# Redistribution of weight-magnitude passes over the attention phases, reordering of early second-layer weight loads, and placement of the last chunk's transposes

A Trainium2 kernel in raw Bass for eight cores, reviewed for correctness before it was run.

## The reference

~~~python
import numpy as np
import jax
import jax.numpy as jnp
def _softmax(x, axis=-1):
    return jax.nn.softmax(x, axis=axis)
def _gelu(x):
    return jax.nn.gelu(x, approximate=True)
def _silu(x):
    return jax.nn.silu(x)
def _sigmoid(x):
    return jax.nn.sigmoid(x)
def _layernorm(x, axis=-1, eps=1e-5):
    m = jnp.mean(x, axis=axis, keepdims=True)
    v = jnp.var(x, axis=axis, keepdims=True)
    return (x - m) / jnp.sqrt(v + eps)
def _scatter_add(tgt, idx, src, axis=0):
    return tgt.at[idx].add(src)
def _segment_sum(src, seg, n):
    return jax.ops.segment_sum(src, seg, n)
kernel_name = 'mk_seq_postln_d1_jaxref_2048_ff2b0a'
def setup_inputs(seed: int = 0):
    np.random.seed(seed)
    _w = jnp.asarray
    def _L0_attn_setup():
        import jax, jax.numpy as jnp
        import numpy as np
        H = 16
        KVH = 4
        D = 128
        HID = 2048
        EPS = 1e-06
        GROUPS = H // KVH
        def elu_plus_one(x):
            return jax.nn.elu(x) + 1.0
        def _repeat_kv(x, b, s):
            x = x.reshape(b, s, KVH, 1, D)
            x = jnp.broadcast_to(x, (b, s, KVH, GROUPS, D))
            return x.reshape(b, s, H * D)
        def _split_heads(x, b, s, nh):
            return x.reshape(b, s, nh, D).transpose(0, 2, 1, 3)
        key = jax.random.key(seed)
        ks = jax.random.split(key, 8)
        s = 0.02
        return {'hidden_states': jax.random.normal(ks[0], (2, 4096, HID), jnp.float32), 'Wq': jax.random.normal(ks[1], (H * D, HID), jnp.float32) * s, 'bq': jnp.zeros((H * D,), jnp.float32), 'Wk': jax.random.normal(ks[2], (KVH * D, HID), jnp.float32) * s, 'bk': jnp.zeros((KVH * D,), jnp.float32), 'Wv': jax.random.normal(ks[3], (KVH * D, HID), jnp.float32) * s, 'bv': jnp.zeros((KVH * D,), jnp.float32), 'Wo': jax.random.normal(ks[4], (HID, H * D), jnp.float32) * s}
    _L0_attn_in = _L0_attn_setup()
    def _L0_ffn_setup():
        import jax, jax.numpy as jnp
        import numpy as np
        D_MODEL = 2048
        D_FF = 8192
        def absmean_quant(w):
            scale = jnp.mean(jnp.abs(w))
            mask = (jnp.abs(w) >= scale * 0.7).astype(w.dtype)
            return jnp.sign(w) * mask
        key = jax.random.key(seed)
        k_x, k_w1, k_w2 = jax.random.split(key, 3)
        x = jax.random.normal(k_x, (4, 4096, D_MODEL), dtype=jnp.float32)
        w1 = jax.random.normal(k_w1, (D_FF, D_MODEL), dtype=jnp.float32)
        b1 = jnp.zeros((D_FF,), dtype=jnp.float32)
        w2 = jax.random.normal(k_w2, (D_MODEL, D_FF), dtype=jnp.float32)
        b2 = jnp.zeros((D_MODEL,), dtype=jnp.float32)
        return {'x': x, 'w1': w1, 'b1': b1, 'w2': w2, 'b2': b2}
    _L0_ffn_in = _L0_ffn_setup()
    _d = {
        "L0_attn_hidden_states": _L0_attn_in["hidden_states"],
        "L0_attn_Wq": _L0_attn_in["Wq"],
        "L0_attn_bq": _L0_attn_in["bq"],
        "L0_attn_Wk": _L0_attn_in["Wk"],
        "L0_attn_bk": _L0_attn_in["bk"],
        "L0_attn_Wv": _L0_attn_in["Wv"],
        "L0_attn_bv": _L0_attn_in["bv"],
        "L0_attn_Wo": _L0_attn_in["Wo"],
        "L0_ffn_w1": _L0_ffn_in["w1"],
        "L0_ffn_b1": _L0_ffn_in["b1"],
        "L0_ffn_w2": _L0_ffn_in["w2"],
        "L0_ffn_b2": _L0_ffn_in["b2"],
    }
    _x0 = _d["L0_attn_hidden_states"]
    _d["L0_attn_hidden_states"] = jax.random.normal(jax.random.fold_in(jax.random.key(seed), 1), (4, 4096, 2048), dtype=_x0.dtype)
    del _x0
    return _d
def reference(L0_attn_hidden_states, L0_attn_Wq, L0_attn_bq, L0_attn_Wk, L0_attn_bk, L0_attn_Wv, L0_attn_bv, L0_attn_Wo, L0_ffn_w1, L0_ffn_b1, L0_ffn_w2, L0_ffn_b2):
    def _L0_attn_ref(hidden_states, Wq, bq, Wk, bk, Wv, bv, Wo):
        import jax, jax.numpy as jnp
        import numpy as np
        H = 16
        KVH = 4
        D = 128
        HID = 2048
        EPS = 1e-06
        GROUPS = H // KVH
        def elu_plus_one(x):
            return jax.nn.elu(x) + 1.0
        def _repeat_kv(x, b, s):
            x = x.reshape(b, s, KVH, 1, D)
            x = jnp.broadcast_to(x, (b, s, KVH, GROUPS, D))
            return x.reshape(b, s, H * D)
        def _split_heads(x, b, s, nh):
            return x.reshape(b, s, nh, D).transpose(0, 2, 1, 3)
        b, s, _ = hidden_states.shape
        q = hidden_states @ Wq.T + bq
        k = hidden_states @ Wk.T + bk
        v = hidden_states @ Wv.T + bv
        k = _repeat_kv(k, b, s)
        v = _repeat_kv(v, b, s)
        q = _split_heads(q, b, s, H)
        k = _split_heads(k, b, s, H)
        v = _split_heads(v, b, s, H)
        sq = elu_plus_one(q)
        sk = elu_plus_one(k)
        kv = jnp.einsum('bhsd,bhse->bhde', sk, v)
        qkv = jnp.einsum('bhsd,bhde->bhse', sq, kv)
        k_sum = sk.sum(axis=2)
        norm = jnp.einsum('bhsd,bhd->bhs', sq, k_sum)
        attn = qkv / (norm[..., None] + EPS)
        attn = attn.transpose(0, 2, 1, 3).reshape(b, s, H * D)
        return attn @ Wo.T
    def _L0_ffn_ref(x, w1, b1, w2, b2):
        import jax, jax.numpy as jnp
        import numpy as np
        D_MODEL = 2048
        D_FF = 8192
        def absmean_quant(w):
            scale = jnp.mean(jnp.abs(w))
            mask = (jnp.abs(w) >= scale * 0.7).astype(w.dtype)
            return jnp.sign(w) * mask
        w1_q = absmean_quant(w1)
        w2_q = absmean_quant(w2)
        h = jnp.einsum('bsd,fd->bsf', x, w1_q) + b1
        h = jax.nn.gelu(h, approximate=False)
        out = jnp.einsum('bsf,df->bsd', h, w2_q) + b2
        return out
    x = L0_attn_hidden_states
    x = _layernorm(x + _L0_attn_ref(x, L0_attn_Wq, L0_attn_bq, L0_attn_Wk, L0_attn_bk, L0_attn_Wv, L0_attn_bv, L0_attn_Wo), axis=-1)
    x = _layernorm(x + _L0_ffn_ref(x, L0_ffn_w1, L0_ffn_b1, L0_ffn_w2, L0_ffn_b2), axis=-1)
    return x
~~~

## The kernel before

This version passed the check below.

Parts that the change does not touch are left out, as marked.

~~~python
import contextlib
import numpy as np
import concourse.bass as bass
import concourse.mybir as mybir
from concourse.bass_utils import run_bass_kernel_spmd
F32 = mybir.dt.float32
BF16 = mybir.dt.bfloat16
FP8 = mybir.dt.float8e4
AF = mybir.ActivationFunctionType
ALU = mybir.AluOpType
EPS_ATTN = 1e-6
EPS_LN = 1e-5
CBAR = float(np.float32(0.7978845608))
K2048 = CBAR * 2048.0
C24 = float(2.0 ** -24)
C07 = float(np.float32(0.7))
KB = 1024
NSC = 32
NCH = 16
NFC = 64
W_KV0 = 8
NW_KV = 26
NW_Q = 32
NW_WO = 16
NW_ATT = NW_KV + NW_Q
NW_FULL = NW_ATT + NW_WO
NW_HALF = 2 * (128 - NW_FULL)
NW_ALL = NW_FULL + NW_HALF
NW_COL2 = NW_ALL - 64
NU = 64
NU_CL = 4
THR2_QUAD = 38
def w_behind_kv(sc):
    a, n = sc - W_KV0, NSC - W_KV0
    return range(NW_KV * a // n, NW_KV * (a + 1) // n) if a >= 0 else range(0)
def w_behind_q(n):
    return range(NW_KV + n // 2, NW_KV + (n + 1) // 2)
def w_behind_wo(i):
    a = NW_ATT + i // 3
    return range(a, a + 1) if i % 3 == 0 and i < 3 * NW_WO else range(0)
def w_behind_u(u):
    n = THR2_QUAD - 2
    return range(NW_HALF * min(u, n) // n, NW_HALF * min(u + 1, n) // n)
def w_slot(i):
    return i % 2 if i < NW_ATT else (i - NW_ATT) % 3
QORD = [(ic, t) for ic in range(13) for t in range(4)]
QORD += [(ic, t) for t in range(4) for ic in range(13, 16)]
ITEMS = [(0, 0), (0, 1), (1, 0), (1, 1), (0, 2), (0, 3), (1, 2), (1, 3)]
ITEMS += [(c, g) for c in range(2, NCH) for g in range(4)]
LAST = {c: ITEMS.index((c, 3)) for c in range(NCH)}
ENDS = {i: c for c, i in LAST.items()}
WO_BANK = [7, 1, 2, 0]
CL_BANK = [[3, 1, 2, 0], [4, 7, 5, 6], [0, 1, 2, 3], [4, 5, 6, 7]]
F2_BANK = [[4, 5, 6, 7], [0, 1, 2, 3]]
THR1_ITEM = 30
W1_PRE = 4
PRE_ITEM = [48, 52, 56, 60]
PRE2_QUAD = [40, 43, 46, 49, 52, 55, 58]
LN_FIRST = 4
W2_PRE = 7
def build_nc():
    nc = bass.Bass("TRN2", target_bir_lowering=False)
    es = contextlib.ExitStack()
    def din(name, shape):
        return nc.dram_tensor(name, shape, F32, kind="ExternalInput").ap()
    xb = din("xb", [8, 4, 128, 2048])
    xres = din("xres", [16, 128, 2048])
    wkh = din("wkh", [4, 128, 2048])
    wvh = din("wvh", [4, 128, 2048])
    wqh = din("wqh", [16, 128, 2048])
    woh = din("woh", [2, 8, 128, 2048])
    w1h = din("w1h", [64, 128, 2048])
    w2h = din("w2h", [4, 16, 128, 2048])
    bq = din("bq", [128, 16])
    bk = din("bk", [128, 512])
    bv = din("bv", [128, 512])
    b1 = din("b1", [128, 64])
    b2 = din("b2", [128, 2048])
    out = nc.dram_tensor("out", [2048, 2048], F32, kind="ExternalOutput").ap()
    x1s = nc.dram_tensor("x1s", [16, 128, 2048], F32, kind="Internal").ap()
    hd = nc.dram_tensor("hd", [2, 2, 128, 64 * 512], BF16, kind="Internal").ap()
    zs = nc.dram_tensor("zs", [16, 128, 2048], F32, kind="Internal").ap()
    w2qd = nc.dram_tensor("w2qd", [4, 128, 64 * 512], FP8, kind="Internal").ap()
    R1 = nc.alloc_sbuf_tensor("R1", [128, 32768], BF16)
    R3 = nc.alloc_sbuf_tensor("R3", [128, 32768], BF16)
    RW = nc.alloc_sbuf_tensor("RW", [128, 16384], BF16)
    MA = nc.alloc_sbuf_tensor("MA", [128, 4096], F32)
    MB = nc.alloc_sbuf_tensor("MB", [128, 4096], F32)
    MC = nc.alloc_sbuf_tensor("MC", [128, 3072], F32)
    r1, r1f = R1.ap(), R1.bitcast(F32).ap()
    r3, r3f, r38 = R3.ap(), R3.bitcast(F32).ap(), R3.bitcast(FP8).ap()
    rw, rwf, rw8 = RW.ap(), RW.bitcast(F32).ap(), RW.bitcast(FP8).ap()
    maf, mab = MA.ap(), MA.bitcast(BF16).ap()
    mbf, mbb, mb8 = MB.ap(), MB.bitcast(BF16).ap(), MB.bitcast(FP8).ap()
    mcf, mcb, mc8 = MC.ap(), MC.bitcast(BF16).ap(), MC.bitcast(FP8).ap()
    ident = nc.alloc_sbuf_tensor("ident", [128, 128], BF16).ap()
    kvsb = nc.alloc_sbuf_tensor("kvsb", [128, 512], BF16).ap()
    ksrep = nc.alloc_sbuf_tensor("ksrep", [128, 512], BF16).ap()
    bq_sb = nc.alloc_sbuf_tensor("bq_sb", [128, 16], F32).ap()
    bq1_sb = nc.alloc_sbuf_tensor("bq1_sb", [128, 16], F32).ap()
    b1_sb = nc.alloc_sbuf_tensor("b1_sb", [128, 64], F32).ap()
    stats = nc.alloc_sbuf_tensor("stats", [128, 8 * 24], F32).ap()
    mv = nc.alloc_sbuf_tensor("mv", [128, 16], F32).ap()
    lnv = nc.alloc_sbuf_tensor("lnv", [128, 8], F32).ap()
    rstd = nc.alloc_sbuf_tensor("rstd", [128, 8], F32).ap()
    thr = nc.alloc_sbuf_tensor("thr", [128, 8], F32).ap()
    c_none = nc.alloc_sbuf_tensor("c_none", [128, 1], F32).ap()
    c_eps_at = nc.alloc_sbuf_tensor("c_eps_at", [128, 1], F32).ap()
    c_eps_ln = nc.alloc_sbuf_tensor("c_eps_ln", [128, 1], F32).ap()
    PBt = [nc.alloc_psum_tensor(f"PB{i}", [128, 512], F32) for i in range(8)]
    PB = [t.ap() for t in PBt]
    PBb = [t.bitcast(BF16).ap() for t in PBt]
    def x_oth(blk, dc):
        return r3[:, blk * 8192 + dc * 512: blk * 8192 + (dc + 1) * 512]
    def x_own(t, dc):
        return r1[:, t * 8192 + dc * 512: t * 8192 + (dc + 1) * 512]
    def x_quarter(blk, q):
        base = r3 if blk < 4 else r1
        o = (blk % 4) * 8192 + q * 2048
        return base[:, o:o + 2048]
# ... lines 121 to 184 left out
    def w2q_sb(s, g, q):
        if s == 0 and g == 0 and q < W2_PRE:
            o = 2 * q * KB if q < 4 else (2 + 2 * q) * KB
            return mb8[:, o:o + 2 * KB]
# ... lines 189 to 228 left out
    def sem(name):
        return es.enter_context(nc.semaphore(name))
# ... lines 231 to 279 left out
    N_THR = [0, 5, 11]
    N_W = [16 * (1 + sum(w_slot(b) == w_slot(i) for b in range(i))) for i in range(NW_FULL)]
    W_PREV = [max([b for b in range(i) if w_slot(b) == w_slot(i)], default=-1) for i in range(NW_FULL)]
    W_LAST = [max(b for b in range(NW_FULL) if w_slot(b) == j) for j in range(3)]
    N_ST = [sum(w_slot(b) == j for b in range(NW_FULL)) for j in range(3)]
# ... lines 285 to 291 left out
    def w2_stage(r):
        if r < W2_PRE:
            return w2_slot7
        j = (r - W2_PRE) % 3
        return maf[:, j * 2048:(j + 1) * 2048] if j < 2 else mcf[:, 0:2048]
    def w2_signal(r):
        return d_s7 if r < W2_PRE else (d_st[0], d_st[1], d_mc)[(r - W2_PRE) % 3]
    def w2_load_no(r):
        if r < W2_PRE:
            return 16 * (r + 1)
        j = (r - W2_PRE) % 3
        return 16 * ((N_ST[j] + 32 if j < 2 else 0) + (r - W2_PRE) // 3 + 1)
    def n_zst(i):
        return 16 * (i // 2 + 1)
    def sync_program(e):
        e.dma_start(out=bk1bc, in_=bk).then_inc(d_bk, 16)
        e.dma_start(out=bvbc, in_=bv).then_inc(d_bv, 16)
        e.dma_start(out=bq_sb, in_=bq).then_inc(d_bq, 16)
        e.dma_start(out=b1_sb, in_=b1).then_inc(d_b1, 16)
        e.wait_ge(v_sk, 8)
        e.wait_ge(t_kv, 8)
        def load_hid(P, half, a, b, signal):
            e.wait_ge(d_hs[2 * P + half], n_hs((b - 1) // 2))
            e.dma_start(out=hid_rows(a, b, half),
                        in_=hd[P, half, :, a * 512:b * 512]).then_inc(signal, 16)
        def load_w(i):
            if W_PREV[i] >= 0:
                e.wait_ge(a_abs, W_PREV[i] + 1)
            e.dma_start(out=stage(w_slot(i)), in_=w_tile(i)).then_inc(d_st[w_slot(i)], 16)
        for i in range(NW_ATT):
            load_w(i)
        e.wait_ge(t_q, 61)
        e.dma_start(out=yslot(0), in_=xres[0]).then_inc(d_yi[0], 16)
        e.dma_start(out=yslot(1), in_=xres[1]).then_inc(d_yi[1], 16)
        load_w(NW_ATT)
        load_w(NW_ATT + 1)
        e.wait_ge(t_q, 64)
        e.dma_start(out=yslot(2), in_=xres[2]).then_inc(d_yi[2], 16)
        e.dma_start(out=b2bc, in_=b2).then_inc(d_b2, 16)
        for i in range(NW_ATT + 2, NW_FULL):
            load_w(i)
        def load_w1(k):
            if k >= 2:
                e.wait_ge(v_w1, k - 1)
            else:
                e.wait_ge(a_abs, W_LAST[k] + 1)
            e.dma_start(out=stage(k % 2), in_=w1h[k]).then_inc(d_st[k % 2], 16)
        def load_half(u):
            if u < 2:
                e.wait_ge(a_abs, NW_FULL)
            elif u == 2:
                e.wait_ge(t_tr, 2 * NCH)
            else:
                e.wait_ge(a_abs, NW_FULL + u - 2)
            e.dma_start(out=stage_half(u), in_=w_half(u)).then_inc(d_h[u % 3], 16)
        for k in range(5):
            load_w1(k)
        for h in range(3):
            load_half(h)
        def load_w2(r):
            if r == 0:
                e.wait_ge(d_x1[2], 16 * 5)
            elif r < W2_PRE or r >= W2_PRE + 3:
                e.wait_ge(v_w2, r if r < W2_PRE else r - 2)
            elif r < W2_PRE + 2:
                e.wait_ge(v_w1, 63 + r - W2_PRE)
            else:
                e.wait_ge(t_m, n_m(63, M3))
                e.wait_ge(p_q, n_qs(31, Q2))
            e.dma_start(out=w2_stage(r), in_=w2h[r // 16, r % 16]).then_inc(w2_signal(r), 16)
        for u in range(NU):
            for h in w_behind_u(u - 1) if u >= 1 else ():
                if h + 3 < NW_HALF:
                    load_half(h + 3)
            if u + 2 in PRE2_QUAD:
                load_w2(PRE2_QUAD.index(u + 2))
            if 5 + u < NFC and u >= 1:
                load_w1(4 + u)
        load_w1(NFC - 1)
        load_w2(W2_PRE)
        load_w2(W2_PRE + 1)
        e.wait_ge(v_w2, W2_PRE)
        load_hid(0, 0, 0, 12, d_ha[0])
        e.wait_ge(t_m, n_m(62, M3))
        load_hid(0, 0, 12, 36, d_ha[1])
        e.wait_ge(t_m, n_m(63, M3))
        load_w2(W2_PRE + 2)
        load_hid(0, 0, 36, 60, d_ha[2])
        for r in range(W2_PRE + 3, 15):
            load_w2(r)
        e.wait_ge(d_hs[2], n_hs(31))
        e.wait_ge(d_hs[3], n_hs(31))
        load_hid(0, 0, 60, 64, d_ha[3])
        e.wait_ge(v_q, n_q(63, VC22))
        e.wait_ge(a_h, n_h(63, H22))
        e.wait_ge(d_hs[1], n_hs(31))
        for i in range(4):
            load_hid(0, 1, 16 * i, 16 * i + 16, d_hb[i])
            load_w2(15 + i)
        for r in range(19, 64):
            load_w2(r)
        e.wait_ge(t_z, 28)
        load_hid(1, 0, 0, 12, d_ha[0])
        load_hid(1, 0, 12, 36, d_ha[1])
        load_hid(1, 0, 36, 60, d_ha[2])
        load_hid(1, 0, 60, 64, d_ha[3])
        def reload_w2(g, qt):
            if qt < 3:
                e.wait_ge(t_w2, 15 * (3 + g) + 4 * (qt + 1))
            else:
                e.wait_ge(t_z, 8 * (4 + g))
            e.dma_start(out=r38[:, qt * 8192:(qt + 1) * 8192],
                        in_=w2qd[g, :, qt * 8192:(qt + 1) * 8192]).then_inc(d_w2l[qt], 16)
        e.wait_ge(d_w2s[0], 16 * 32)
        e.wait_ge(d_w2s[1], 16 * 32)
        for qt in range(4):
            reload_w2(0, qt)
        for i in range(4):
            load_hid(1, 1, 16 * i, 16 * i + 16, d_hb[i])
        for g in range(1, 4):
            for qt in range(4):
                reload_w2(g, qt)
        for j in range(3):
            e.wait_ge(d_o2[j], 16 * (3 if j < 2 else 2))
    def gpsimd_program(e):
        for q in range(4):
            e.dma_start(out=rw[:, q * 2048:(q + 1) * 2048], in_=wkh[q]).then_inc(d_wk[q], 16)
            e.dma_start(out=x_quarter(0, q), in_=xb[0, q]).then_inc(d_x0[q], 16)
        for q in range(4):
            e.dma_start(out=rw[:, 8192 + q * 2048: 8192 + (q + 1) * 2048],
                        in_=wvh[q]).then_inc(d_wv[q], 16)
        e.memset(ident, 1.0).then_inc(p_id)
        e.wait_ge(p_id, 1)
        e.affine_select(ident, ident, pattern=[[-1, 128]], compare_op=ALU.is_equal, fill=0.0,
                        base=0, channel_multiplier=1).then_inc(p_id)
        for blk in range(1, 8):
            for q in range(4):
                e.dma_start(out=x_quarter(blk, q), in_=xb[blk, q]).then_inc(
                    d_xq[q] if blk == 1 else d_x[blk], 16)
        e.wait_ge(t_kv, 8)
        for ic in range(2):
            e.dma_start(out=wq_sb(ic), in_=wqh[ic]).then_inc(d_wq[ic], 16)
        e.wait_ge(v_sv, NSC)
        e.wait_ge(v_kb, NSC)
        e.dma_start(out=wq_sb(2), in_=wqh[2]).then_inc(d_wq[2], 16)
        e.wait_ge(t_kv, NSC)
        for ic in range(3, 16):
            e.wait_ge(t_q, 4 * (ic - 2))
            e.dma_start(out=wq_sb(ic), in_=wqh[ic]).then_inc(d_wq[ic % 3], 16)
            if ic - 3 < 8:
                e.dma_start(out=wo_pair(0, ic - 3), in_=woh[0, ic - 3]).then_inc(d_wo[0], 16)
        for pr in range(8):
            if pr % 4 == 0:
                e.wait_ge(t_q, 55 + 3 * (pr // 4))
            e.dma_start(out=wo_pair(1, pr), in_=woh[1, pr]).then_inc(d_wo[1], 16)
        e.wait_ge(d_b2, 16)
        for c in range(NCH):
            e.wait_ge(v_xb, c + 1)
            e.tensor_tensor(yslot(c), yslot(c), b2bc, ALU.add).then_inc(p_b2)
            e.wait_ge(p_b2, c + 1)
            e.dma_start(out=x1s[c], in_=yslot(c)).then_inc(d_x1[c % 3], 16)
            if c + 3 < NCH:
                e.wait_ge(d_x1[c % 3], 16 * (c // 3 + 1))
                e.dma_start(out=yslot(c + 3), in_=xres[c + 3]).then_inc(d_y[c % 3], 16)
            if c == 14:
                e.wait_ge(t_wo, 64)
                e.tensor_tensor(xsum(0, 1), xblk(0, 0, 0), xblk(0, 0, 1), ALU.add).then_inc(p_bs)
        e.wait_ge(a_x1T, 32)
        e.wait_ge(d_x1[0], 16 * 6)
# ... lines 461 to 530 left out
    def tensor_program(e):
        def kv_products(sc):
            e.wait_ge(v_sk, sc + 1)
            e.wait_ge(v_sv, sc + 1)
            for h in range(4):
                ins = e.matmul(PB[4 + h][:, 0:129], sk_sb(sc)[:, h * 128:(h + 1) * 128],
                               sv_sb(sc)[:, h * 129:(h + 1) * 129],
                               start=(sc == 0), stop=(sc == NSC - 1))
            ins.then_inc(t_kv)
        def quarter(blk, q, w, done):
            for c in range(4):
                if q == 0 and w is wv_sb:
                    e.wait_ge(v_kb, 4 * blk + c + 1)
                elif q == 0 and blk == 1:
                    e.wait_ge(v_sv, c + 1)
                for dc in range(4 * q, 4 * q + 4):
# ... lines 547 to 563 left out
        for q in range(4):
            quarter(1, q, wv_sb, t_v)
        for sc in range(8, NSC):
            blk, cc = sc // 4, sc % 4
            xs = x_oth if blk < 4 else x_own
# ... lines 569 to 584 left out
            ins.then_inc(t_v)
        kv_products(NSC - 1)
        def qkv(m):
            h = QORD[m][0] // 4
            e.wait_ge(v_sq, m + 1)
            if m == 0:
                e.wait_ge(v_kvev, 8)
            if m >= 2:
                e.wait_ge(a_l, m - 1)
                e.wait_ge(v_at, m - 1)
            e.matmul(PB[5 + m % 2], ksrep[:, h * 128:(h + 1) * 128], sq_sb(m),
                     start=True, stop=True).then_inc(t_n)
            e.matmul(PB[3 + m % 2], kvsb[:, h * 128:(h + 1) * 128], sq_sb(m),
                     start=True, stop=True).then_inc(t_qk)
        e.wait_ge(v_sv, NSC)
        e.wait_ge(v_kb, NSC)
        for n, (ic, t) in enumerate(QORD):
            if n >= 3:
                e.wait_ge(v_sq, n - 2)
            if t == 0:
                e.wait_ge(d_wq[ic % 3], 16 * (ic // 3 + 1))
            for dc in range(16):
                ins = e.matmul(PB[n % 3], wq_sb(ic)[:, dc * 128:(dc + 1) * 128], x_own(t, dc),
                               start=(dc == 0), stop=(dc == 15))
            ins.then_inc(t_q)
            if n >= 2:
                qkv(n - 2)
        def transposes(c):
            e.wait_ge(v_xb, c + 1)
            if c == 0:
                e.wait_ge(a_l, 64)
                e.wait_ge(p_id, 2)
            for half in range(2):
                if c >= 1:
                    e.wait_ge(a_x1T, 2 * c - 1 + half)
                for j in range(8):
                    dc = half * 8 + j
                    ins = e.transpose(PBb[5 + half][:, j * 128:(j + 1) * 128],
                                      x1bf[:, dc * 128:(dc + 1) * 128], ident)
                ins.then_inc(t_tr)
        def threshold(no, bank):
            e.wait_ge(v_thr, N_THR[no] + no + 2)
            e.matmul(PB[bank][:, 0:1], ones, thr[:, 6:7], start=True, stop=True).then_inc(t_thr)
        for i, (c, g) in enumerate(ITEMS):
            if i == 0:
                e.wait_ge(v_kvev, 8)
                e.wait_ge(d_wo[0], 128)
            elif i <= 3:
                e.wait_ge(v_sq, (0, 62, 63, 64)[i])
            else:
                e.wait_ge(v_y, i - 3)
            if i == 4:
                e.wait_ge(d_wo[1], 128)
            if g == 0 and c % 4 == 0:
                e.wait_ge(v_at, QORD.index((15, c // 4)) + 1)
            for ic in range(16):
                ins = e.matmul(PB[WO_BANK[i % 4]], attn_chunk(c, ic), wo_sb(ic, g),
                               start=(ic == 0), stop=(ic == 15))
            ins.then_inc(t_wo)
            if i < 2:
                qkv(62 + i)
            if i - 4 in ENDS:
                transposes(ENDS[i - 4])
            if i == THR1_ITEM:
                threshold(0, 4)
        for u in range(NU_CL):
            j, P = u // 2, u % 2
            e.wait_ge(v_w1, 2 * j + 2)
            for o, (th, par) in enumerate(((0, 0), (0, 1), (1, 0), (1, 1))):
                if u == 0:
                    e.wait_ge(v_y, (60, 62, 63, 64)[o])
                    e.wait_ge(a_x1T, 16)
                if u == 1:
                    if o == 0:
                        e.wait_ge(v_thr, N_THR[1])
                        e.wait_ge(a_x1T, 24)
                    if o == 2:
                        e.wait_ge(a_x1T, 32)
                if u >= 2:
                    e.wait_ge(a_h, 4 * (u - 2) + 4)
                for dc in range(16):
                    ins = e.matmul(PB[CL_BANK[u][o]], w1q_sb(2 * j + par)[:, dc * 128:(dc + 1) * 128],
                                   xblk(P, dc // 8, th)[:, (dc % 8) * 512:(dc % 8 + 1) * 512],
                                   start=(dc == 0), stop=(dc == 15))
                ins.then_inc(t_cl)
                if u == 0 and o == 2:
                    transposes(15)
        def product(u, i, w, x):
            for dc in range(8):
                ins = e.matmul(PB[m_bank(u, i)], w[:, dc * 128:(dc + 1) * 128], x[:, dc * 512:(dc + 1) * 512],
                               start=(dc == 0), stop=(dc == 7))
            ins.then_inc(t_m)
        for u in range(NU_CL, NU):
            j, P = u // 2, u % 2
            first = u == NU_CL
            if u == THR2_QUAD:
                e.wait_ge(v_q, n_q(u - 1, VH1))
                threshold(1, THR2_BANK)
            if P == 0:
                e.wait_ge(p_q, n_qs(j, Q1))
            if u < NU_CL + 2:
                e.wait_ge(v_bs, 2 * P + 2)
            if first:
                e.wait_ge(a_h, 12)
            elif u >= NU_CL + 2:
                e.wait_ge(v_q, n_q(u - 2, VC22))
            product(u, M1, w_sum(j, 1), xsum(P, 0))
            if u < NU_CL + 2:
                e.wait_ge(v_bs, 4 + 2 * P + 2)
            if not first:
                e.wait_ge(a_c, n_c(u - 1, C1))
                e.wait_ge(v_q, n_q(u - 1, VF2))
            product(u, M4, w_half_block(2 * j + 1, 1), xblk(P, 1, 0))
            if not first:
                e.wait_ge(a_c, n_c(u - 1, C4))
            product(u, M5, w_sum(j, 0), xblk(P, 1, 1))
            if P == 0:
                e.wait_ge(p_q, n_qs(j, Q6))
            if u < NU_CL + 2:
                e.wait_ge(p_bs, P + 1)
            if not first:
                e.wait_ge(a_c, n_c(u - 1, C5))
                e.wait_ge(v_q, n_q(u - 1, VF1))
            product(u, M6, w_sum(j, 2), xsum(P, 1))
            if P == 0:
                e.wait_ge(p_q, n_qs(j, Q7))
            if u == THR2_QUAD:
                e.wait_ge(v_thr, N_THR[2])
            if first:
                e.wait_ge(a_h, 16)
            else:
                e.wait_ge(v_q, n_q(u - 1, VH1))
            product(u, M7, w_sum(j, 3), xsum(P, 2))
            if P == 0:
                e.wait_ge(p_q, n_qs(j, Q2))
            if not first:
                e.wait_ge(v_q, n_q(u - 1, VF))
            product(u, M2, w_sum(j, 4), xblk(P, 0, 0))
            if not first:
                e.wait_ge(v_q, n_q(u - 1, VH2))
            product(u, M3, w_half_block(2 * j, 0), xblk(P, 0, 1))
        for s in range(2):
            for g in range(4 if s == 0 else 3):
                for P in range(2):
                    p = s * 8 + 2 * g + P
                    for q in range(16):
                        if P == 0:
                            if s == 0:
                                e.wait_ge(v_w2, g * 16 + q + 1)
                            elif q % 4 == 0:
                                e.wait_ge(d_w2l[q // 4], 16 * (g + 1))
                        if g == 0 and P == 0 and q in (0, 3, 9, 15):
                            e.wait_ge(d_ha[(0, 3, 9, 15).index(q)], 16 * (s + 1))
                        if g == 0 and P == 1 and q % 4 == 0:
                            e.wait_ge(d_hb[q // 4], 16 * (s + 1))
                        for j in range(4):
                            fc = 4 * q + j
                            for cc in range(4):
                                if fc == 0:
                                    if p >= 2:
                                        e.wait_ge(v_z, 4 * (p - 2) + cc + 1)
                                    elif p == 0:
                                        e.wait_ge(a_c, n_c(63, C5))
                                        e.wait_ge(v_q, n_q(63, VF2) if cc else n_q(62, VC22))
                                    elif cc == 0:
                                        e.wait_ge(v_q, n_q(63, VC22))
# ... lines 751 to 753 left out
                                if fc == 63:
                                    ins.then_inc(t_z)
                        if P == 1 and q < 15:
                            ins.then_inc(t_w2)
        for c in range(8):
            e.wait_ge(v_z, 48 + c + 1)
            for q in range(16):
                if c == 0 and q % 4 == 0:
                    e.wait_ge(d_w2l[q // 4], 16 * 4)
                for j in range(4):
# ... lines 764 to 769 left out
    def vector_program(e):
# ... lines 771 to 790 left out
        def make_sk(sc):
# ... lines 792 to 795 left out
            elif sc >= 10:
                e.wait_ge(t_kv, sc - 1)
            e.scalar_tensor_tensor(sk_sb(sc), ek(sc), 1.0, kb1(sc), ALU.min, ALU.max).then_inc(v_sk)
        def make_sv(sc, bank):
            e.wait_ge(t_v, sc + 1)
# ... lines 801 to 806 left out
        for b in range(2):
# ... lines 808 to 811 left out
            for sc in range(4 * b, 4 * b + 4):
                make_sv(sc, sc % 4)
        for sc in range(8, NSC):
            add_bk(sc, sc % 2)
            make_sk(sc)
            make_sv(sc, 2 + sc % 2)
        e.wait_ge(t_kv, NSC)
        for h in range(4):
            e.tensor_copy(kvsb[:, h * 128:(h + 1) * 128], PB[4 + h][:, 0:128]).then_inc(v_kvev)
            e.tensor_copy(ksrep[:, h * 128:(h + 1) * 128],
                          PB[4 + h][:, 128:129].to_broadcast([128, 128])).then_inc(v_kvev)
        def normalise(m):
            e.wait_ge(t_qk, m + 1)
            e.wait_ge(a_r, m + 1)
            e.tensor_tensor(attn(QORD[m][1], QORD[m][0]), PB[3 + m % 2], rn(m), ALU.mult).then_inc(v_at)
        e.wait_ge(v_sv, NSC)
        for n, (ic, t) in enumerate(QORD):
            e.wait_ge(a_eq, n + 1)
            e.tensor_scalar(eq(n), eq(n), 1.0, None, ALU.min).then_inc(v_m)
            e.wait_ge(v_m, n + 1)
            if n >= 4:
                e.wait_ge(t_qk, n - 3)
            e.scalar_tensor_tensor(sq_sb(n), PB[n % 3], bq1_sb[:, ic:ic + 1], eq(n),
                                   ALU.add, ALU.max).then_inc(v_sq)
            if n >= 3:
                normalise(n - 3)
# ... lines 838 to 882 left out
        def tern_w2(g, q):
# ... lines 884 to 892 left out
            elif q == 0:
                e.wait_ge(a_abs, NW_ALL)
            elif q == W2_PRE:
                e.wait_ge(t_m, n_m(62, M3))
            ternary(w2q_sb(0, g, q), w2_stage(r), 1, n_tern[0], v_w2)
# ... lines 898 to 995 left out
        def aggregate(s):
            e.wait_ge(v_bz, 32 * (s + 1))
            e.wait_ge(a_rs, NCH)
            for c in range(8):
                e.bn_aggr(mv[:, 2 * c:2 * c + 2], st_all(c)).then_inc(v_lt)
        for q in range(W2_PRE, 16):
            tern_w2(0, q)
        for c in range(4):
# ... lines 1004 to 1044 left out
    def scalar_program(e):
# ... lines 1046 to 1053 left out
        e.wait_ge(v_init, 6)
        for sc in range(NSC):
            e.wait_ge(v_kb, sc + 1)
            if sc >= 2:
# ... lines 1058 to 1061 left out
        def inverse(m):
# ... lines 1063 to 1065 left out
            else:
                e.wait_ge(v_sk, NSC)
            e.activation(rn(m), PB[5 + m % 2], AF.Ln, bias=c_eps_at).then_inc(a_l)
            e.wait_ge(a_l, m + 1)
            e.activation(rn(m), rn(m), AF.Exp, scale=-1.0).then_inc(a_r)
        e.wait_ge(d_bq, 16)
        e.wait_ge(v_sk, NSC)
        for n, (ic, t) in enumerate(QORD):
            e.wait_ge(t_q, n + 1)
            if n >= 2:
                e.wait_ge(v_sq, n - 1)
            e.activation(eq(n), PB[n % 3], AF.Exp, bias=bq_sb[:, ic:ic + 1]).then_inc(a_eq)
            if n >= 3:
                inverse(n - 3)
            for i in w_behind_q(n):
                abs_tile(i)
        inverse(61)
        inverse(62)
        inverse(63)
        def chunk_rstd(c):
            e.wait_ge(v_ag, c + 1)
            if c >= 2:
                e.wait_ge(v_x1, c - 1)
            if c >= 1:
                e.wait_ge(a_rs, c)
            e.activation(lnv[:, c % 2:c % 2 + 1], mv[:, 2 * (c % 2) + 1:2 * (c % 2) + 2], AF.Ln,
                         bias=c_eps_ln).then_inc(a_ls)
            e.wait_ge(a_ls, c + 1)
            e.activation(rstd[:, c % 2:c % 2 + 1], lnv[:, c % 2:c % 2 + 1], AF.Exp,
                         scale=-0.5).then_inc(a_rs)
        def evict_x1T(c):
            for half in range(2):
                e.wait_ge(t_tr, 2 * c + half + 1)
                e.activation(x1T_chunk(c, half),
                             PBb[5 + half].rearrange("p (dc s) -> p dc s", dc=8),
                             AF.Copy).then_inc(a_x1T)
        for i in range(64):
            if i - 1 in ENDS:
                chunk_rstd(ENDS[i - 1])
            if i - 4 in ENDS:
                evict_x1T(ENDS[i - 4])
            for w in w_behind_wo(i):
                abs_tile(w)
        chunk_rstd(15)
        def rstd_all():
            e.wait_ge(v_lt, 8)
            e.wait_ge(v_x1, NCH)
            e.activation(lnv, mv.rearrange("p (c two) -> p c two", two=2)[:, :, 1], AF.Ln,
                         bias=c_eps_ln).then_inc(a_ls2)
            e.wait_ge(a_ls2, 1)
            e.activation(rstd, lnv, AF.Exp, scale=-0.5).then_inc(a_rs2)
        def load_x1r(s, g, c):
            i = s * 32 + g * 8 + c
            if i == 0:
                for j in range(3):
                    e.wait_ge(d_x1[j], 16 * (6 if j == 0 else 5))
                e.wait_ge(v_thr, N_THR[2])
            if i >= 2:
                e.wait_ge(d_zs[i % 2], n_zst(i - 2))
                e.wait_ge(v_bz, i - 1)
            e.dma_start(out=zt(i), in_=x1s[s * 8 + c, :, g * 512:(g + 1) * 512]).then_inc(d_zt[i % 2], 16)
        def store_hid(u, half):
            j, P = u // 2, u % 2
            e.wait_ge(a_h, n_h(u, H21 if half == 0 else H22))
            e.dma_start(out=hd[P, half, :, 2 * j * 512:(2 * j + 2) * 512],
                        in_=hb_half(P, half)).then_inc(d_hs[2 * P + half], 16)
        def gelu(u, half, par, src):
            j, P = u // 2, u % 2
            if j == 0 and P == 1:
                e.wait_ge(p_b2, NCH)
            if j >= 1 and par == 0:
                e.wait_ge(d_hs[2 * P + half], n_hs(j - 1))
            e.activation(hb(P, half, par), src, AF.Gelu,
                         bias=b1_sb[:, 2 * j + par:2 * j + par + 1]).then_inc(a_h)
        e.wait_ge(d_b1, 16)
        for u in range(NU_CL):
            for o, (th, par) in enumerate(((0, 0), (0, 1), (1, 0), (1, 1))):
                e.wait_ge(t_cl, 4 * u + o + 1)
                gelu(u, th, par, PB[CL_BANK[u][o]])
                if o % 2 == 1:
                    store_hid(u, th)
                if u == 0 and o == 2:
                    evict_x1T(15)
            for h in w_behind_u(u):
                abs_half(h)
        def copy_product(u, i, k, slot):
            e.wait_ge(t_m, n_m(u, i))
            if u >= NU_CL + 2:
                e.wait_ge(a_h, n_h(u - 2, H22))
            e.activation(tq(u, slot), PB[m_bank(u, i)], AF.Copy).then_inc(a_c)
        for u in range(NU_CL, NU):
            halves = list(w_behind_u(u))
            if u > NU_CL:
                e.wait_ge(v_q, n_q(u - 1, VC12))
                gelu(u - 1, 1, 0, tq(u - 1, 2))
            copy_product(u, M1, C1, 0)
            if u > NU_CL:
                store_hid(u - 1, 0)
            for h in halves[:1]:
                abs_half(h)
            copy_product(u, M4, C4, 1)
            copy_product(u, M5, C5, 2)
            if u > NU_CL:
                e.wait_ge(v_q, n_q(u - 1, VC22))
                gelu(u - 1, 1, 1, tq(u - 1, 0))
            for h in halves[1:]:
                abs_half(h)
            if u > NU_CL:
                store_hid(u - 1, 1)
            e.wait_ge(v_q, n_q(u, VF))
            gelu(u, 0, 0, tq(u, 3))
            e.wait_ge(v_q, n_q(u, VC21))
            gelu(u, 0, 1, tq(u, 1))
        store_hid(NU - 1, 0)
        e.wait_ge(v_q, n_q(NU - 1, VC12))
        gelu(NU - 1, 1, 0, tq(NU - 1, 2))
        e.wait_ge(v_q, n_q(NU - 1, VC22))
        gelu(NU - 1, 1, 1, tq(NU - 1, 0))
        store_hid(NU - 1, 1)
        for g in range(4):
            for c in range(8):
                load_x1r(0, g, c)
        rstd_all()
        for g in range(3):
            for c in range(8):
                load_x1r(1, g, c)
        for c in range(8):
            if c == 0:
                e.wait_ge(d_zs[0], 16 * 28)
                e.wait_ge(d_zs[1], 16 * 28)
                for j in range(3):
                    e.wait_ge(d_o1[j], 16 * (3 if j < 2 else 2))
            if c < 3:
                e.dma_start(out=zbuf(c % 3)[:, 0:1536], in_=zs[8 + c, :, 0:1536]).then_inc(d_zb[c % 3], 16)
                e.dma_start(out=zbuf(c % 3)[:, 1536:2048],
                            in_=x1s[8 + c, :, 1536:2048]).then_inc(d_zb[c % 3], 16)
        for c in range(8):
            e.wait_ge(v_lt, 8 + c + 1)
            e.wait_ge(v_ln, 8)
            e.activation(lnv[:, c:c + 1], mv[:, 2 * c + 1:2 * c + 2], AF.Ln, bias=c_eps_ln).then_inc(a_ls2)
            e.wait_ge(a_ls2, 2 + c)
            e.activation(rstd[:, c:c + 1], lnv[:, c:c + 1], AF.Exp, scale=-0.5).then_inc(a_rs2)
            if c + 3 < 8:
                n = c + 3
                e.wait_ge(d_o2[c % 3], 16 * (c // 3 + 1))
                e.dma_start(out=zbuf(n % 3)[:, 0:1536], in_=zs[8 + n, :, 0:1536]).then_inc(d_zb[n % 3], 16)
                e.dma_start(out=zbuf(n % 3)[:, 1536:2048],
                            in_=x1s[8 + n, :, 1536:2048]).then_inc(d_zb[n % 3], 16)
    with nc.Block() as block:
        block.sync(sync_program)
        block.gpsimd(gpsimd_program)
        block.vector(vector_program)
        block.scalar(scalar_program)
        block.tensor(tensor_program)
    es.close()
    return nc
_NC_CACHE = {}
def kernel(L0_attn_hidden_states, L0_attn_Wq, L0_attn_bq, L0_attn_Wk,
           L0_attn_bk, L0_attn_Wv, L0_attn_bv, L0_attn_Wo,
           L0_ffn_w1, L0_ffn_b1, L0_ffn_w2, L0_ffn_b2):
    def f32(a):
        return np.asarray(a, dtype=np.float32)
# ... lines 1228 to 1264 left out
~~~

## The change

The change smooths the Scalar engine's load. It starts the absolute-sum passes over the FFN weights more gently in the K/V phase, moves four of them from the Q phase to the output projection, and spreads the resulting twenty at five per twelve work items. It brings two second-layer weight loads ahead of a large hidden-state load, so that ternarisation is not starved when the second matmul begins. It also runs one more FFN product before the last chunk's transposes and eviction, giving that chunk's layer norm more time to finish.

~~~diff
--- before.py
+++ after.py
@@ -19,10 +19,10 @@
 NCH = 16
 NFC = 64
 W_KV0 = 8
 NW_KV = 26
-NW_Q = 32
-NW_WO = 16
+NW_Q = 28
+NW_WO = 20
 NW_ATT = NW_KV + NW_Q
 NW_FULL = NW_ATT + NW_WO
 NW_HALF = 2 * (128 - NW_FULL)
 NW_ALL = NW_FULL + NW_HALF
@@ -30,15 +30,17 @@
 NU = 64
 NU_CL = 4
 THR2_QUAD = 38
 def w_behind_kv(sc):
-    a, n = sc - W_KV0, NSC - W_KV0
-    return range(NW_KV * a // n, NW_KV * (a + 1) // n) if a >= 0 else range(0)
+    def upto(sc):
+        return max(0, (sc - W_KV0) // 2) if sc <= 16 else 4 + (NW_KV - 4) * (sc - 16) // (NSC - 16)
+    return range(upto(sc), upto(sc + 1))
 def w_behind_q(n):
-    return range(NW_KV + n // 2, NW_KV + (n + 1) // 2)
+    return range(NW_KV + n // 2, NW_KV + (n + 1) // 2) if n < 2 * NW_Q else range(0)
 def w_behind_wo(i):
-    a = NW_ATT + i // 3
-    return range(a, a + 1) if i % 3 == 0 and i < 3 * NW_WO else range(0)
+    def upto(i):
+        return min(NW_WO, (5 * i + 11) // 12)
+    return range(NW_ATT + upto(i), NW_ATT + upto(i + 1))
 def w_behind_u(u):
     n = THR2_QUAD - 2
     return range(NW_HALF * min(u, n) // n, NW_HALF * min(u + 1, n) // n)
 def w_slot(i):
@@ -374,11 +376,12 @@
         load_hid(0, 0, 0, 12, d_ha[0])
         e.wait_ge(t_m, n_m(62, M3))
         load_hid(0, 0, 12, 36, d_ha[1])
         e.wait_ge(t_m, n_m(63, M3))
-        load_w2(W2_PRE + 2)
+        for r in range(W2_PRE + 2, W2_PRE + 5):
+            load_w2(r)
         load_hid(0, 0, 36, 60, d_ha[2])
-        for r in range(W2_PRE + 3, 15):
+        for r in range(W2_PRE + 5, 15):
             load_w2(r)
         e.wait_ge(d_hs[2], n_hs(31))
         e.wait_ge(d_hs[3], n_hs(31))
         load_hid(0, 0, 60, 64, d_ha[3])
@@ -666,9 +669,9 @@
                     ins = e.matmul(PB[CL_BANK[u][o]], w1q_sb(2 * j + par)[:, dc * 128:(dc + 1) * 128],
                                    xblk(P, dc // 8, th)[:, (dc % 8) * 512:(dc % 8 + 1) * 512],
                                    start=(dc == 0), stop=(dc == 15))
                 ins.then_inc(t_cl)
-                if u == 0 and o == 2:
+                if u == 0 and o == 3:
                     transposes(15)
         def product(u, i, w, x):
             for dc in range(8):
                 ins = e.matmul(PB[m_bank(u, i)], w[:, dc * 128:(dc + 1) * 128], x[:, dc * 512:(dc + 1) * 512],
@@ -1143,9 +1146,9 @@
                 e.wait_ge(t_cl, 4 * u + o + 1)
                 gelu(u, th, par, PB[CL_BANK[u][o]])
                 if o % 2 == 1:
                     store_hid(u, th)
-                if u == 0 and o == 2:
+                if u == 0 and o == 3:
                     evict_x1T(15)
             for h in w_behind_u(u):
                 abs_half(h)
         def copy_product(u, i, k, slot):
~~~

## The check

The check is the build for the chip, then a run in the instruction-level simulator with its race detector on. The run must end, and the outputs must be finite and agree with the reference within bounds. The ways it can end:

A. it passes
B. a data race: two accesses to the same memory (SBUF, PSUM or DRAM) that nothing orders, a PSUM bank conflict among them
C. a semaphore race: a wait that different increments can meet, or an increment or clear that is not ordered with a wait and can change what the wait sees
D. deadlock or hang: instructions wait on each other for ever, whether the build finds the cycle, the simulator stops, or the run times out
E. NaN or inf turns up in an output or on the way
F. wrong values: finite, but they differ from the reference by more than the check allows
G. a read of memory that was never written or still holds another tile's data, or an access out of bounds
H. the build refuses the kernel: no space, an operand or instruction that the hardware rules do not allow, or a check of the builder such as low-precision accumulation
I. the chip stops the program with an error

## The review, before the run

**Tile coverage.** `NW_FULL` stays 26+28+20 = 74.
- K/V: `upto(8)=0`, `upto(16)=4`, `upto(17)=5`, `upto(32)=26`. This covers tiles 0..25 once each.
- Q: odd `n` from 1 to 55 gives tiles 26..53.
- Output projection: `(5*i+11)//12` gives tile 54 at i=0 and reaches 20 after i=45. This covers tiles 54..73.

Order is ascending throughout, so `a_abs` still counts tiles. Column indices and `NW_HALF` = 108 are unchanged.

**Stage slots and DMA counts.** Slots 0 and 1 now carry 27+7 = 34 loads each and slot 2 carries 6. `N_W`, `W_PREV`, `W_LAST` and `N_ST` are derived from `w_slot`. Tile 54 reuses slot 0 after `a_abs` 53, and tile 55 reuses slot 1 after 54. `load_w1(0)` waits for 73 and `load_w1(1)` for 74. Each reload follows the consumer of the previous load, so no two loads in flight share a `d_st` semaphore.

**Weakened implicit ordering (first load into slot 2).** Tile 56 has `W_PREV` = -1. The sync queue used to reach slot 2 after `a_abs` 58 (Scalar at n=63); now it gets there after 54 (n=55).
- The direct guard is still `e.wait_ge(t_q, 64)`.
- The old order could not have protected `eq`, `rn` or `sq_sb`. `inverse(61..63)` and Vector's last Q work came after `a_abs` 58 as well. The slot must therefore already lie over memory whose last reader is covered by `t_q`, such as the `wq_sb` tiles.
- `yslot(0..2)` and `b2bc` fit the x_own quarters 2 and 3, released by `t_q` 61 and 64.

**First threshold.** Tile 63 moves from item 15 to item 21 on Scalar. To get there Scalar needs `chunk_rstd(4)` (chunk ending at item 19) and `evict_x1T(3)` (transposed at item 19). Tensor asks for the threshold at `THR1_ITEM` = 30. There is no cycle unless Vector's elided wait sits before about item 20. `load_w1(0)` and `load_w1(1)` follow Scalar items 43 and 45, before `PRE_ITEM` 48.

**Last transposes.** `transposes(15)` writes banks 5 and 6, while u=0 uses 3, 1, 2, 0. The u=1 products reach bank 5 only at o=2, behind `e.wait_ge(a_x1T, 32)`. Its o=0 and o=1 products use banks 4 and 7.
- The fourth product needs `v_y` 64 and w1 tile 1, neither of which depends on `t_tr` 32.
- Tensor signals `t_cl` 4 before the transposes. Scalar consumes it, runs the fourth gelu and the store, and only then waits for `t_tr`. Both sides moved together, so there is no cycle.
- `load_half(2)` waits for `t_tr` 32 explicitly.
- The fourth gelu no longer follows `t_tr` 32. Its destination is the second half of a contiguous `hb_half(0, 1)` whose first half was already written before that event.

**Second-layer loads.** Load 9 keeps its `t_m` and `p_q` waits. Loads 10 and 11 wait for `v_w2` 8 and 9, which are Vector's tiles 7 and 8; both tiles were loaded earlier. Those ternaries do not need `d_ha[2]`, so delaying `load_hid(0, 0, 36, 60, ...)` makes no cycle. Tensor needs it only at q=9. Stages 0 and 1 are overwritten after their readers. The lost `d_hs[0]` ordering at j=29 could not have guarded the hidden buffer, which is written until j=31.

**Numerics, shapes, initialisation.** The same sums land in the same columns; operands and dtypes are unchanged. The PSUM page's rule that two engines must not touch one bank and quadrant at once still holds by the waits above.

**Least trust.** The elided address map for stage 2 and `hb(0, 1, 1)`, and the elided Vector placement of the first threshold. The visible waits and the previous pass argue for safety in each.

Chances: A 83%, B 7%, C 2%, D 4%, E 0.5%, F 1.5%, G 1%, H 0.5%, I 0.5%.

Forecast: A.

## The result

The version passed the check. It also gave the right result on a Trainium2 chip.

## An earlier try

An earlier version of this change deadlocked:

~~~text
DeadlockException: Deadlock detected!
simulate(): machine quiescent with 5 timeline(s) still parked — deadlock:
  core 0 I-11638: parked on SemWait { wait: SyncWait { sync_type: semaphore, id: 210, ant_name: Some("v_xb"), wait_mode: sem_ge_imm, wait_value: Some(12), wait_reg: None }, receive_overhead_ns: 12 }
  core 0 I-203: parked on SemWait { wait: SyncWait { sync_type: semaphore, id: 222, ant_name: Some("a_abs"), wait_mode: sem_ge_imm, wait_value: Some(73), wait_reg: None }, receive_overhead_ns: 0 }
  core 0 I-2655: parked on SemWait { wait: SyncWait { sync_type: semaphore, id: 129, ant_name: Some("d_st0"), wait_mode: sem_ge_imm, wait_value: Some(560), wait_reg: None }, receive_overhead_ns: 11 }
  core 0 I-5879: parked on SemWait { wait: SyncWait { sync_type: semaphore, id: 192, ant_name: Some("t_tr"), wait_mode: sem_ge_imm, wait_value: Some(23), wait_reg: None }, receive_overhead_ns: 4 }
  core 0 I-917: parked on SemWait { wait: SyncWait { sync_type: semaphore, id: 210, ant_name: Some("v_xb"), wait_mode: sem_ge_imm, wait_value: Some(12), wait_reg: None }, receive_overhead_ns: 8 }
  Core 0: ACT waits for PE, PE waits for DVE, DVE waits for SP, SP waits for ACT.
[cut]
~~~

From that version to this one:

~~~diff
--- before.py
+++ after.py
@@ -31,35 +31,36 @@
 NU_CL = 4
 THR2_QUAD = 38
 def w_behind_kv(sc):
     def upto(sc):
         return max(0, (sc - W_KV0) // 2) if sc <= 16 else 4 + (NW_KV - 4) * (sc - 16) // (NSC - 16)
     return range(upto(sc), upto(sc + 1))
 def w_behind_q(n):
     return range(NW_KV + n // 2, NW_KV + (n + 1) // 2) if n < 2 * NW_Q else range(0)
 def w_behind_wo(i):
-    a = NW_ATT + i // 3
-    return range(a, a + 1) if i % 3 == 0 and i < 3 * NW_WO else range(0)
+    def upto(i):
+        return min(NW_WO, (5 * i + 11) // 12)
+    return range(NW_ATT + upto(i), NW_ATT + upto(i + 1))
 def w_behind_u(u):
     n = THR2_QUAD - 2
     return range(NW_HALF * min(u, n) // n, NW_HALF * min(u + 1, n) // n)
 def w_slot(i):
     return i % 2 if i < NW_ATT else (i - NW_ATT) % 3
 QORD = [(ic, t) for ic in range(13) for t in range(4)]
 QORD += [(ic, t) for t in range(4) for ic in range(13, 16)]
 ITEMS = [(0, 0), (0, 1), (1, 0), (1, 1), (0, 2), (0, 3), (1, 2), (1, 3)]
 ITEMS += [(c, g) for c in range(2, NCH) for g in range(4)]
 LAST = {c: ITEMS.index((c, 3)) for c in range(NCH)}
 ENDS = {i: c for c, i in LAST.items()}
 WO_BANK = [7, 1, 2, 0]
 CL_BANK = [[3, 1, 2, 0], [4, 7, 5, 6], [0, 1, 2, 3], [4, 5, 6, 7]]
 F2_BANK = [[4, 5, 6, 7], [0, 1, 2, 3]]
-THR1_ITEM = 34
+THR1_ITEM = 30
 W1_PRE = 4
 PRE_ITEM = [48, 52, 56, 60]
 PRE2_QUAD = [40, 43, 46, 49, 52, 55, 58]
 LN_FIRST = 4
 W2_PRE = 7
 def build_nc():
     nc = bass.Bass("TRN2", target_bir_lowering=False)
     es = contextlib.ExitStack()
     def din(name, shape):
~~~

## Which parts matter

Each of these was run through the same check:

- the change without its part at lines 23 to 24 (from `NW_Q = 32`) of the kernel before: passed the check
- the change without its part at lines 34 to 40 (from `a, n = sc - W_KV0, NSC - W_KV0`) of the kernel before: deadlocked ("DeadlockException: Deadlock detected! / simulate(): machine quiescent with 5 timeline(s) still parked — deadlock: /   core 0 I-10443: parked on SemWait { wait: SyncWait { sync_type: semaphore, id: 224, ant_name: Some("a_l"), wait_mode: sem_ge_imm, wait_value: Some(56), wait_reg: None }, receive_overhead_ns: 12 }")
- the change without its part at lines 378 to 380 (from `load_w2(W2_PRE + 2)`) of the kernel before: passed the check

## Why

The riskiest part is the pace of the absolute-sum passes. The Scalar engine must count enough of them before the sync queue may load the first w1 tile. The earlier try shows this limit.

**The earlier deadlock, in code order.**
- With 28 + 20 tiles, slot 0 carries 27 + 7 = 34 loads, so the parked wait for `d_st0` at 560 = 16·35 is for `load_w1(0)`.
- That load waits for `a_abs` 73, which is tile 72.
- At one tile per three items, tile 72 stood at item 54 on Scalar.
- `evict_x1T(11)` stands before it, at item 51 (chunk 11 ends at item 47), and waits for `t_tr` 23.
- Tensor must pass `e.wait_ge(v_xb, c + 1)` with c = 11 to give that. This is one of the two waits parked on `v_xb` 12; the other is GpSimd's at c = 11.
- Vector stood at the wait for 560. Its lines are left out; the tool says "PE waits for DVE, DVE waits for SP, SP waits for ACT."

**Why this version holds.** With `min(NW_WO, (5 * i + 11) // 12)`, tile 72 falls on item 43 and tile 73 on item 45. To finish item 43, Scalar needs `chunk_rstd` and evictions only up to chunk 9, and so `v_ag` 10 and `v_xb` 10. In the deadlocked run Tensor had already passed `transposes(10)`, which needs `v_xb` 11. Scalar had also reached item 51, so work placed by item 50 would have been done. The fix also set `THR1_ITEM` from 34 back to 30. Tensor was parked at item 51, past both values, so the pace explains the cycle; the pace alone with 34 was not run.

**The bound in the Q phase.** `if n < 2 * NW_Q` stops the passes at tile 53. The run with the old helper functions and the new sizes deadlocked.
- Without the bound, n = 57 on Scalar takes tile 54.
- The sync queue issues `load_w(NW_ATT)`, tile 54, only after `e.wait_ge(t_q, 61)`.
- Tensor at n = 59 has given `t_q` 60 and enters `qkv(57)`, which waits for `a_l` 56; that is the parked wait printed.
- `inverse(55)` gives it, at n = 58 on Scalar, after tile 54.

So Scalar waits for sync, sync for Tensor, Tensor for Scalar. The body of `abs_tile` is left out and only this one wait is printed, so the other two links are inferred. The old functions would also have taken tiles 54 to 57 a second time in the output projection.

**Sizes.** Restoring `NW_Q = 32` and `NW_WO = 16` passed with the new functions. The new functions work at either split; the new split needs functions that respect it.

**Second-layer loads.** Loads 10 and 11 wait for `v_w2` 8 and 9, whose tiles 7 and 8 are loaded earlier. The old order passed too, so this part is not needed for correctness.

**Last transposes.** They write banks 5 and 6. The u = 0 products use 3, 1, 2, 0, and the u = 1 products reach bank 5 only at o = 2, behind `e.wait_ge(a_x1T, 32)`. The change without this move was not run.

**Not settled.** The address of stage slot 2 and the second half of `hb_half(0, 1)` rest on lines left out. For these the evidence is that the runs passed with the race detector on and that the chip gave the right result.

## On a chip

The chip run gave the right result, so little is left open for this version beyond other timings. The Trainium skill's PSUM page says that colliding readers near the edge of the overlap window can get wrong data even without the error being raised. That the moved transposes stay clear of such a collision rests on the code's bank numbers and the `t_tr` and `a_x1T` waits.

## The review in hindsight

The forecast was right. The deciding step was the count that `load_w1(0)` and `load_w1(1)` "follow Scalar items 43 and 45, before `PRE_ITEM` 48". The earlier try failed on exactly this relation, with tile 72 at item 54.

The ranking was weaker. That relation got one clause at the end of the threshold paragraph, while "Least trust" went to the stage 2 address, `hb(0, 1, 1)` and the first threshold. The clause also compared item numbers only. It did not list what Scalar must pass before item 43, namely `chunk_rstd` and evictions up to chunk 9, which the visible `scalar_program` gives. That list would have made the ordering firmer, though Vector's own order stands in lines left out.

The coverage step "odd `n` from 1 to 55" was correct. It did not say that the new bound `n < 2 * NW_Q` is what keeps tile 54 out of the Q phase, where its load waits for `t_q` 61.

"Both sides moved together, so there is no cycle" is right that there is no cycle; the two sentences before it give the reason. By the visible waits, moving either side alone would not close a cycle either (not run).

## What to carry to other kernels

When work is moved between phases of one in-order engine, find the loads that wait for its count and the engine that waits for those loads. Then check that the work stands before any wait of its own engine that depends on that chain. When a phase's quota shrinks, check that its loop stops at the new quota: here the old Q-phase function with the smaller `NW_Q` reached a tile whose load waited on the same phase, and the run deadlocked.
